# A change to a kernel

A Trainium2 kernel in raw Bass. Each change is traced through the code before it is run; then its result is given, and at the end why.

## The inputs

The reference program's inputs, by name, type and shape:

~~~text
x: float32 [8, 128, 512]
itok_B_1_7: int32 [8]
itok_Bx16_0_63: int32 [8, 16]
itok_B_207_1644: int32 [8]
L0_cond_weight: float32 [512, 512]
L0_cond_bias: float32 [512]
L0_cond_lora_a_weights: float32 [8, 16, 512]
L0_cond_lora_b_weights: float32 [8, 512, 16]
L0_cond_scaling_factors: float32 [8]
L0_attn_w_qkv: float32 [768, 512]
L0_attn_b_qkv: float32 [768]
L0_attn_w_dense: float32 [512, 512]
L0_attn_b_dense: float32 [512]
L0_cond2_Wq: float32 [4096, 512]
L0_cond2_Wk: float32 [1024, 512]
L0_cond2_Wv: float32 [1024, 512]
L0_cond2_Wo: float32 [512, 4096]
L0_cond2_q_norm_w: float32 [128]
L0_cond2_k_norm_w: float32 [128]
L0_cond2_k_cache: float32 [64, 32, 8, 128]
L0_cond2_v_cache: float32 [64, 32, 8, 128]
L0_ffn_W: float32 [512, 512]
L0_ffn_b: float32 [512]
L0_ffn_A: float32 [64, 512]
L0_ffn_B: float32 [512, 64]
L0_ffn_gate_w: float32 [4, 512]
L0_ffn_gate_b: float32 [4]
~~~

## The kernel

This version passes the check below. Parts that the changes do not touch are left out, as marked.

~~~python
from contextlib import ExitStack
import numpy as np
import concourse.bass as bass
from concourse import mybir
ALU = mybir.AluOpType
ACT = mybir.ActivationFunctionType
AX = mybir.AxisListType
F32 = mybir.dt.float32
F32R = mybir.dt.float32r
BF16 = mybir.dt.bfloat16
I32 = mybir.dt.int32
P = 128
B, S, D = 8, 128, 512
KT = D // P
H1, G1, D1 = 32, 8, 16
# ... lines 16 to 18 left out
G, REP, HD = 8, 4, 128
PAGES, PSIZE, NPP = 64, 32, 16
L = PSIZE * NPP
LT = L // P
NT = LT + 1
QKV2 = (REP + 2) * HD
SCALE2 = 1.0 / float(np.sqrt(HD))
# ... lines 26 to 33 left out
MASKED = -1e30
# ... lines 35 to 38 left out
def wait(eng, sem, value):
    if isinstance(value, int) and value <= 0:
        return
    eng.wait_ge(sem, value)
# ... lines 43 to 51 left out
def phase1(nc, ctx, t, x1t_h, x1t_l, ident, consts, raw, raw_in, x1_dram, kv_dram, pages, gathered, ps):
    with ExitStack() as memory:
        sb = lambda n, s, d=F32: memory.enter_context(nc.sbuf_tensor("a_" + n, s, d))
        sem = lambda n: ctx.enter_context(nc.semaphore("a_" + n))
        SC, PT, M0, M1, M2 = (0, 1, 2, 3), 4, 5, 6, 7
        ROWS = 32
# ... lines 58 to 74 left out
        sin = sb("sin", [P, D1])
# ... lines 76 to 82 left out
        sm = sb("sm", [P, 2, 4, P])
        pr = sb("pr", [P, 4, 4, P])
        pt = sb("pt", [P, 2, 8, 4, P])
        vz = sb("vz", [P, 2, G1, 2, D1])
# ... lines 87 to 89 left out
        causal = sb("causal", [P, P])
        blocks = sb("blocks", [P, 2])
# ... lines 92 to 99 stand in the diff
        la_in, lb_in, b_cond_in, kv_in = sem("la_in"), sem("lb_in"), sem("b_cond_in"), sem("kv_in")
        wc_in = [sem(f"wc_in{o}") for o in range(KT)]
# ... lines 102 to 104 left out
        low_ps, low_sb, yt_ps, yt_sb = sem("low_ps"), sem("low_sb"), sem("yt_ps"), sem("yt_sb")
        q_ps, kv_ps, qkv_sb = sem("q_ps"), sem("kv_ps"), sem("qkv_sb")
# ... lines 107 to 113 stand in the diff
        de_ps, xb_sb, x1_sb, x1_out = sem("de_ps"), sem("xb_sb"), sem("x1_sb"), sem("x1_out")
        xt_ps, xh_sb, xl_sb = sem("xt_ps"), sem("xh_sb"), sem("xl_sb")
# ... lines 116 to 125 left out
        rest = ((blocks, "blocks"), (causal, "causal"), (wd, "wd"), (b_dense, "b_dense"))
        def run_sync(sp, ahead):
# ... lines 128 to 176 left out
        def run_tensor(pe, ahead):
            def low_rank(a):
# ... lines 179 to 182 left out
                for k in range(KT):
                    mm = pe.matmul(ps[:, M0, 0:P], la[:, k], xt[:, k], start=k == 0, stop=k == KT - 1)
                mm.then_inc(low_ps, 1)
            def cond(a):
# ... lines 187 to 190 left out
                for o in range(KT):
# ... lines 192 to 196 left out
                    mm = pe.matmul(ps[:, M1, o * P:(o + 1) * P], lb[:, o * P:(o + 1) * P], low[:], start=False, stop=True)
                mm.then_inc(yt_ps, 1)
            def project_q(a):
# ... lines 200 to 203 left out
                for k in range(KT):
                    mm = pe.matmul(ps[:, M2, :], yt[:, k], wq[:, k, 0:D], start=k == 0, stop=k == KT - 1)
                mm.then_inc(q_ps, 1)
            def project_kv(a):
# ... lines 208 to 210 left out
                for k in range(KT):
                    mm = pe.matmul(ps[:, M1, 0:QKV1 - D], yt[:, k], wq[:, k, D:], start=k == 0, stop=k == KT - 1)
                mm.then_inc(kv_ps, 1)
            def turn_k(a):
# ... lines 215 to 217 left out
                for k in range(KT):
                    mm = pe.transpose(ps[:, M2, k * P:(k + 1) * P], flat[:, k * P:(k + 1) * P], ident[:])
                mm.then_inc(kt_ps, 1)
            def turn_q(a):
                pe.wait_ge(rope_done, a + 1)
                for k in range(KT):
                    mm = pe.transpose(ps[:, M1, k * P:(k + 1) * P], qr[:, k * P:(k + 1) * P], ident[:])
                mm.then_inc(qt_ps, 1)
            def scores(b, half):
# ... lines 227 to 230 left out
                for k in (2 * half, 2 * half + 1):
                    cols = slice(k % 2 * 2 * P, (k % 2 + 1) * 2 * P)
                    for r in range(4):
                        rows = slice(ROWS * r, ROWS * (r + 1))
                        mm = pe.matmul(ps[:, SC[r], cols], qt[rows, k], bd[rows, k].rearrange("p j s -> p (j s)"),
# ... lines 236 to 238 left out
            def turn_probs(b, c):
                pe.wait_ge(pn_sb, 8 * b + c + 1)
                wait(pe, pt_sb[(c + 1) % 2], 4 * b + (c + 1) // 2)
                for j in range(4):
                    mm = pe.transpose(ps[:, PT, j * P:(j + 1) * P], pr[:, c % 4, j], ident[:])
                mm.then_inc(pt_ps, 1)
            def context(b):
# ... lines 246 to 253 left out
                for half in range(2):
                    for pair in range(2):
                        for r in range(4):
                            mm = pe.matmul(ps[ROWS * r:ROWS * (r + 1), bank, 2 * P * pair:2 * P * (pair + 1)],
# ... lines 258 to 260 left out
                mm.then_inc(pv_done, 1)
            def dense(d):
# ... lines 263 to 268 left out
                for k in range(KT):
                    mm = pe.matmul(ps[:, M0, :], cxt[:, k], wd[:, k], start=k == 0, stop=k == KT - 1)
                mm.then_inc(de_ps, 1)
            def turn_x1(d):
                pe.wait_ge(x1_sb, d + 1)
                for k in range(KT):
                    mm = pe.transpose(ps[:, M0, k * P:(k + 1) * P], x1[:, d % 2, k * P:(k + 1) * P], ident[:])
                mm.then_inc(xt_ps, 1)
            project_next_q, project_next_kv, turn_next_q, turn_next_k, next_scores = ahead
            def slot(b):
                if inside(b - 1):
                    turn_probs(b - 1, 6)
                if b == LAST + 1:
                    pe.wait_ge(masked, 8 * B)
# ... lines 283 to 333 left out
        def run_scalar(act, ahead):
            def low_out(a):
# ... lines 336 to 339 left out
                act.activation(low[:], ps[:, M0, 0:P], ACT.Copy, scale=chosen[:, a:a + 1]).then_inc(low_sb, 1)
            def y_out(a):
# ... lines 342 to 345 left out
                wait(act, q_ps, a)
                for o in range(KT):
                    op = act.activation(yt[:, o], ps[:, M1, o * P:(o + 1) * P], ACT.Identity, bias=b_cond[:, o:o + 1])
                op.then_inc(yt_sb, 1)
            def qt_out(a):
                act.wait_ge(qt_ps, a + 1)
# ... lines 352 to 363 stand in the diff
                wait(act, pv_done, b - 1)
                act.activation(pt[:, b % 2, c].rearrange("p j s -> p (j s)"), ps[:, PT, :], ACT.Copy).then_inc(pt_sb[1], 1)
# ... lines 366 to 372 left out
            next_q_weights, next_kv_weights, next_squares, next_kv, next_queries, next_cache_keys, next_keys, next_cache_values = ahead
            def slot(b):
                if inside(b + 1):
                    low_out(b + 1)
                if inside(b):
                    exponent(b, 0)
                    exponent(b, 1)
# ... lines 380 to 440 left out
        def run_vector(dve, ahead):
            def choose_adapters():
# ... lines 443 to 445 left out
                dve.tensor_scalar(chosen[:], adapter_f[:], which[:, 0:1], ls[:, 0:1], ALU.is_equal, ALU.mult).then_inc(chosen_sb, 1)
            def kv_out(a):
# ... lines 448 to 450 left out
                dve.tensor_tensor(qkv[:, D:], ps[:, M1, 0:QKV1 - D], b_qkv[:, D:], ALU.add).then_inc(qkv_sb, 1)
            def q_out(a):
                if a == 0:
                    dve.wait_ge(qkv_in, 16 * QKV_LOADS)
                dve.wait_ge(q_ps, a + 1)
                wait(dve, rope_ab, a)
                wait(dve, v_sb, a)
                dve.tensor_tensor(qkv[:, 0:D], ps[:, M2, :], b_qkv[:, 0:D], ALU.add).then_inc(qkv_sb, 1)
            def rope_of_first():
# ... lines 460 to 463 left out
                dve.tensor_tensor(rope_b[:, :, 0:half], qk[:, :, half:], over(sin[:, 0:half], NQK), ALU.mult).then_inc(rope_first, 1)
            def rope_sum(a):
# ... lines 466 to 470 left out
                dve.tensor_tensor(qr[:], rope_a[:, 0:H1].rearrange("p h d -> p (h d)"),
                                  rope_b[:, 0:H1].rearrange("p h d -> p (h d)"), ALU.add)
                shape = [P, G1, 4, D1]
                dve.tensor_tensor(kr[:], rope_a[:, H1:].unsqueeze(2).broadcast_to(shape),
                                  rope_b[:, H1:].unsqueeze(2).broadcast_to(shape), ALU.add).then_inc(rope_done, 1)
            def keys_out(a):
# ... lines 477 to 479 left out
                wait(dve, sc_ps, 8 * a)
                for j in range(2):
                    op = dve.tensor_scalar(bd[:, :, j], ps[:, M2, :].rearrange("p (k s) -> p k s", s=P), blocks[:, j:j + 1], None, ALU.mult)
                op.then_inc(bd_sb, 1)
            def mask(b, c):
                dve.wait_ge(sc_ps, 8 * b + c + 1)
                wait(dve, exp_done, 8 * b + c - 1)
# ... lines 487 to 497 stand in the diff
                dve.tensor_copy(pt[:, b % 2, c].rearrange("p j s -> p (j s)"), ps[:, PT, :]).then_inc(pt_sb[0], 1)
            def invert(b, c):
                dve.wait_ge(exp_done, 8 * b + c + 1)
                heads = slice(4 * c, 4 * c + 4)
                dve.reciprocal(ri[:, heads], rs[:, heads]).then_inc(ri_sb, 1)
            def residual(d):
# ... lines 504 to 507 left out
                dve.tensor_tensor(x1[:, d % 2], ps[:, M0, :], xb[:, d % 2], ALU.add).then_inc(x1_sb, 1)
            def x1_rest(d):
# ... lines 510 to 516 stand in the diff
                    mask(b, 3)
                    invert(b, 0)
# ... lines 519 to 524 left out
                if b == LAST:
                    next_low_weights(0, 2)
                    next_low_weights(0, 3)
# ... lines 528 to 531 left out
                if b == LAST:
                    next_low_kv_weights(0)
# ... lines 534 to 545 left out
                if b == LAST:
                    next_products(Item(0, 0))
# ... lines 548 to 552 left out
                    rope_sum(b + 1)
                if inside(b):
# ... lines 555 to 561 stand in the diff
                    residual(b - 1)
                if b == LAST:
                    next_values(Item(0, 0))
# ... lines 565 to 573 left out
                if b == LAST:
                    next_queries(Item(0, 0))
# ... lines 576 to 587 left out
        def run_gpsimd(pool, ahead):
            def rope(a):
# ... lines 590 to 596 left out
                pool.tensor_tensor(rope_b[:, :, half:], qk[:, :, 0:half], over(sin[:, half:], NQK), ALU.mult).then_inc(rope_ab, 1)
# ... lines 598 to 605 left out
            def normalize(b, c):
                pool.wait_ge(ri_sb, 8 * b + c + 1)
                pool.tensor_tensor(pr[:, c % 4], pr[:, c % 4], wide(ri[:, 4 * c:4 * c + 4], P), ALU.mult).then_inc(pn_sb, 1)
            def with_bias(b):
# ... lines 610 to 613 left out
                pool.tensor_tensor(xb[:, b % 2], xin[:], b_dense[:], ALU.add).then_inc(xb_sb, 1)
            next_q_weights, next_kv_weights, next_queries, next_rms, next_keys, next_cache_keys, next_cache_values = ahead
# ... lines 616 to 653 left out
def tables(nc, ctx, memory, t, consts):
    mask_row, cw, sw = consts
    sb = lambda n, s, d=F32: memory.enter_context(nc.sbuf_tensor("t_" + n, s, d))
    sem = lambda n: ctx.enter_context(nc.semaphore("t_" + n))
    lens = sb("lens", [P, B], I32)
    lenf = sb("lenf", [P, B])
    key_row = sb("key_row", [P, NT * P])
    token = sb("token", [P, 1])
    inv = sb("inv", [P, HD // 2])
    norms = sb("norms", [P, 2, HD])
# ... lines 664 to 675 left out
    def load_key_row(sp):
        sp.dma_start(key_row[:], t["key_row"]).then_inc(key_row_in, 16)
    done = [0]
    def then(dve, op):
        done[0] += 1
        op.then_inc(step, 1)
        dve.wait_ge(step, done[0])
    def table_angles(dve):
        dve.wait_ge(loaded, 16 * len(loads))
        then(dve, dve.tensor_copy(lenf[:], lens[:]))
        then(dve, dve.tensor_scalar(pos[:], lenf[:], token[:, 0:1], None, ALU.add))
        then(dve, dve.tensor_tensor(angle[:], wide(pos[:], HD // 2), over(inv[:], B), ALU.mult))
        then(dve, dve.tensor_scalar(turns[:], angle[:], 1.0 / (2 * np.pi), 12582912.0, ALU.mult, ALU.add))
        then(dve, dve.tensor_scalar(turns[:], turns[:], 12582912.0, None, ALU.subtract))
        for part in TWO_PI:
            then(dve, dve.scalar_tensor_tensor(out=angle[:], in0=turns[:], scalar=-part, in1=angle[:], op0=ALU.mult, op1=ALU.add))
        then(dve, dve.tensor_scalar(angle[:], angle[:], 3.1415925, -3.1415925, ALU.min, ALU.max))
# ... lines 693 to 705 stand in the diff
        dve.tensor_tensor(cw[:, :, kind, 0:h], cosine[:], over(lo, B), ALU.mult)
        dve.tensor_tensor(cw[:, :, kind, h:], cosine[:], over(hi, B), ALU.mult)
        dve.tensor_tensor(sw[:, :, kind, 0:h], minus_sine[:], over(hi, B), ALU.mult)
        dve.tensor_tensor(sw[:, :, kind, h:], sine[:], over(lo, B), ALU.mult)
    def table_sines(act):
        act.wait_ge(step, 9)
        act.activation(sine[:], angle[:], ACT.Sin).then_inc(sines, 1)
        act.activation(half_sine[:], angle[:], ACT.Sin, scale=0.5).then_inc(sines, 1)
    return load_tables, load_key_row, table_angles, table_masks, table_cosines, table_products, table_sines
def phase2_consts(nc, ctx):
    sb = lambda n, s, d: ctx.enter_context(nc.sbuf_tensor(n, s, d))
    return (sb("mask_row", [P, B, NT * P], BF16),
            sb("cw", [P, B, 2, HD], F32), sb("sw", [P, B, 2, HD], F32))
class Item:
    def __init__(self, g, b):
        self.g, self.b = (g, b) if b < B else (g + 1, b - B)
        self.n = self.g * B + self.b
    def ahead(self, k):
        return Item(self.g, self.b + k)
    def before(self):
        if isinstance(self.n, int) and self.n == 0:
            return None
        return Item(self.g, self.b - 1) if self.b else Item(self.g - 1, B - 1)
# ... lines 729 to 735 stand in the diff
    DONE = G * B
# ... lines 737 to 743 left out
    HT, LT = 6, 7
# ... lines 745 to 772 left out
    def load(sp):
        sp.wait_ge(wql_sb, KT * (G + 1))
        sp.wait_ge(wkvl_sb, G + 1)
        sp.dma_start(bt, t["bt"]).then_inc(weights_in, 16)
        sp.dma_start(b_ffn, t["b_ffn"]).then_inc(weights_in, 16)
        sp.wait_ge(qab_sb, DONE)
        sp.wait_ge(kab_sb, DONE)
# ... lines 780 to 787 left out
    def turn(pe, b):
        wait(pe, htl_sb, b)
        if b == 0:
            pe.wait_ge(qtl_sb, DONE)
        pe.wait_ge(h_sb, REP * (DONE - B + b + 1))
        for i in range(KT):
            mm = pe.transpose(ps[:, HT, i * P:(i + 1) * P], hacc[:, b, i * P:(i + 1) * P], ident[:])
        mm.then_inc(ht_ps, 1)
    def product(pe, b, place, cols, closed):
        h, l = ht_h[b % 2], ht_l[b % 2]
        for i in range(KT):
            pe.matmul(place, h[:, i], w_h[:, i, cols], start=i == 0, stop=False)
            pe.matmul(place, h[:, i], w_l[:, i, cols], start=False, stop=False)
            mm = pe.matmul(place, l[:, i], w_h[:, i, cols], start=False, stop=closed and i == KT - 1)
        return mm
    def gate(pe, b):
        pe.wait_ge(htl_sb, b + 1)
        if b == 0:
            pe.wait_ge(wql_sb, KT * (G + 1))
# ... lines 807 to 820 stand in the diff
    def low_rank(pe, b):
        pe.wait_ge(low_sb, b + 1)
        if b == 0:
            pe.wait_ge(pl_sb, len(BY_PE) * DONE)
        pe.transpose(lowt_of(b), flat(low[:, b % 2]), ident[:]).then_inc(lowt_ps, 1)
    def add_low_rank(pe, b):
# ... lines 827 to 829 left out
        for cols in (slice(0, CUT), slice(CUT, D)):
            pe.matmul(rows_of(b)[:, cols], lowt[:, b % 2], bt_h[:, cols], start=False, stop=False)
            mm = pe.matmul(rows_of(b)[:, cols], lowt[:, b % 2], bt_l[:, cols], start=False, stop=cols.stop == D)
        mm.then_inc(done_ps, 1)
# ... lines 834 to 865 left out
    def choose(dve, b):
# ... lines 867 to 870 left out
        dve.tensor_tensor(sc[:, k], gate_of(b)[:, 0:NR], b_gate[:], ALU.add).then_inc(sc_sb, 1)
# ... lines 872 to 874 left out
        dve.scalar_tensor_tensor(out=weight[:, k], in0=sc[:, k], scalar=top[:, k:k + 1], in1=first[:],
                                 op0=ALU.is_ge, op1=ALU.mult).then_inc(weight_sb, 1)
# ... lines 877 to 891 left out
    def finish(dve, b):
        dve.wait_ge(done_ps, b + 1)
        dve.tensor_tensor(hacc[:, b], rows_of(b), hacc[:, b], ALU.add).then_inc(y_sb, 1)
# ... lines 895 to 905 left out
    def prepare(pool):
# ... lines 907 to 909 left out
        for b in range(B):
            pool.wait_ge(ht_ps, b + 1)
            pool.tensor_tensor(hacc[:, b], x1[b], b_ffn, ALU.add).then_inc(xb_sb, 1)
    return ((load_small, load, store), (turn, gate, rest, low_rank, batches), (h_out, split_b, rows_act),
            (h_rest, choose, rows_dve), prepare)
def phase2(nc, t, x1t_h, x1t_l, ident, consts, raw, raw_in, half, kv_dram, x1_dram, out, pages, gathered, ps, first_stage):
    mask_row, cw, sw = consts
    with ExitStack() as ctx:
        sb = lambda n, s, d=F32: ctx.enter_context(nc.sbuf_tensor("b_" + n, s, d))
        sem = lambda n: ctx.enter_context(nc.semaphore("b_" + n))
        (sync_first, tensor_first, scalar_first, vector_first, gpsimd_first), (xl_sb, x1_out) = first_stage
        SC, PT, OT, SM, PJQ, PJK = 0, 2, 4, 5, 6, 7
        OUT = (SM, OT, OT, SM)
        NK = NT * P
        CUT = NK // 2
        LEAD = 512 - CUT
# ... lines 926 to 935 left out
        rstd = sb("rstd", [P, 4, REP + 1])
# ... lines 937 to 943 stand in the diff
        wo_h, wo_l = sb("wo_h", [P, REP, D], F32R), sb("wo_l", [P, REP, D], F32R)
# ... lines 945 to 948 left out
        ck_in, cv_in = sem("ck_in"), sem("cv_in")
# ... lines 950 to 962 stand in the diff
        oh_sb, ol_sb, h_sb = sem("oh_sb"), sem("ol_sb"), sem("h_sb")
        flat_ps = ps[:].rearrange("p a b -> p (a b)")
        score_row = flat_ps[:, SC * 512 + LEAD:SC * 512 + LEAD + NK]
        turned_row = flat_ps[:, PT * 512:PT * 512 + NK].rearrange("p (i s) -> p i s", s=P)
        def slots(eng, slot):
            def head(g):
                for b in range(B):
                    m = Item(g, b)
                    one, two = m.ahead(1), m.ahead(2)
                    slot(m, one if one.exists() else None, two if two.exists() else None, m.before())
# ... lines 973 to 979 left out
            return W3 - D if isinstance(g, int) and g == G else QKV2 - D
# ... lines 981 to 987 stand in the diff
        def by_tile(ap):
# ... lines 989 to 993 left out
        def _(sp):
            def chunk(g, c):
                if c < KT:
                    wait(sp, wol_sb, KT * (g - 1) + c + 1)
                else:
                    wait(sp, wql_sb, KT * (g + 1))
                    wait(sp, wkvl_sb, g + 1)
# ... lines 1001 to 1061 left out
        def _(pe):
# ... lines 1063 to 1066 left out
            def project(m, bank, cols, done):
                if m.g == 0:
                    pe.wait_ge(xl_sb, m.b + 1)
                for k in range(KT):
                    if m.b == 0 and done is q_ps:
                        pe.wait_ge(wql_sb, KT * (m.g + 1) if m.g == 0 else KT * m.g + k + 1)
                    mm = three(ps[:, bank, 0:cols.stop - cols.start], (x1t_h[:, m.b, k], x1t_l[:, m.b, k]),
                               (w_h[:, k, cols], w_l[:, k, cols]), k == 0, k == KT - 1)
                mm.then_inc(done, 1)
            def project_q(m):
                wait(pe, qtl_sb, m.n)
                project(m, PJQ, slice(0, REP * HD), q_ps)
            def project_kv(m):
                wait(pe, knl_sb, m.n)
                if m.b == 0:
                    pe.wait_ge(wkvl_sb, m.g + 1)
# ... lines 1083 to 1088 stand in the diff
            def turn_new(m):
                pe.wait_ge(kr_sb, m.n + 1)
                pe.transpose(ps[:, PJK, 0:P], ka[:], ident[:]).then_inc(kn_ps, 1)
            def scores(m, h):
                k = m.b % 2
                if h == 0:
# ... lines 1095 to 1101 stand in the diff
                mm.then_inc(sc_ps, 1)
            def turn_probs(m, h):
                pe.wait_ge(exp_sb, REP * m.n + h + 1)
                wait(pe, pl_sb, len(BY_PE) * m.n + BY_PE.index(h))
                for i in range(NT):
                    mm = pe.transpose(turned_row[:, i], pf[:, h % 2, i * P:(i + 1) * P], ident[:])
                mm.then_inc(pt_ps, 1)
# ... lines 1109 to 1111 left out
            def values_of_highs(m):
                wait(pe, h_sb, REP * m.n - 1)
                pe.wait_ge(vcl_sb, m.n + 1)
                pe.wait_ge(ph_sb, len(BY_PE) * (m.n + 1))
# ... lines 1116 to 1122 stand in the diff
                for h, l, i in value_pairs(m):
                    mm = pe.matmul(ps[:, OT, :], h, p_l[:, i], start=False, stop=i == LT)
                mm.then_inc(pv_ps, 1)
            def out(m, h):
                if h == 0:
# ... lines 1128 to 1135 stand in the diff
                three(ps[:, OUT[h], :], (o_h[:, tile], o_l[:, tile]), (wo_h[:, h], wo_l[:, h])).then_inc(wo_ps, 1)
            turn_rows, gate_rows, rest_rows, low_rows, batches = pe_ffn
            def slot(m, one, two, last):
                before = last.before() if last else None
# ... lines 1140 to 1143 left out
                if one:
                    turn_q(one)
                scores(m, 2)
                if last:
                    values_of_highs(last)
                scores(m, 3)
                if last:
                    values_of_lows(last)
# ... lines 1152 to 1178 left out
            values_of_highs(end)
            values_of_lows(end)
            low_rows(pe, 0)
            for h in range(REP):
                out(end, h)
            batches(pe)
        @block.scalar
        def _(act):
            def q_weights(g, c):
                if c == 0:
                    wait(act, q_ps, B * g)
                act.wait_ge(raw_in[c], 16 * (2 * g + 1))
                act.activation(w_h[:, c, 0:D], raw[:, c, 0:D], ACT.Copy).then_inc(wqh_sb, 1)
            def kv_weights(g):
                wait(act, k_ps, B * g)
                cols = slice(D, D + kv_width(g))
# ... lines 1195 to 1201 stand in the diff
                wait(act, rstd_sb, m.n)
                for h in range(REP):
                    op = act.activation(squares_out[:, h], ps[:, PJQ, h * P:(h + 1) * P], ACT.Square, accum_out=ss[:, h:h + 1])
                op.then_inc(qsq_sb, 1)
            def new_kv(m):
                act.wait_ge(k_ps, m.n + 1)
                wait(act, rstd_sb, m.n)
                act.activation(squares_out[:, REP], ps[:, PJK, 0:HD], ACT.Square, accum_out=ss[:, REP:REP + 1]).then_inc(ksq_sb, 1)
                wait(act, pv_ps, m.n - 3)
                act.activation(vn_h[:, m.b % 4], ps[:, PJK, HD:2 * HD], ACT.Copy).then_inc(vnh_sb, 1)
            def queries(m):
                act.wait_ge(qt_ps, m.n + 1)
                wait(act, sc_ps, REP * (m.n - 1))
                act.activation(qt_h[:, m.b % 2], ps[:, PJQ, :], ACT.Copy).then_inc(qth_sb, 1)
            def cache_keys(m):
                act.wait_ge(ck_in, 16 * (m.n + 1))
                wait(act, sc_ps, REP * (m.n - 1))
                act.activation(kt_h[:, m.b % 2, 0:L], ck[:], ACT.Copy).then_inc(kch_sb, 1)
            def new_keys(m):
                act.wait_ge(kn_ps, m.n + 1)
                act.activation(kt_h[:, m.b % 2, L:], ps[:, PJK, 0:P], ACT.Copy).then_inc(knh_sb, 1)
            def cache_values(m):
                act.wait_ge(cv_in, 16 * LT * (m.n + 1))
                wait(act, pv_ps, m.n - 1)
                act.activation(v_h[:, m.b % 2], cv[:], ACT.Copy).then_inc(vch_sb, 1)
            def turned_by_dve(h):
                return sum(other <= h for other in BY_DMA)
# ... lines 1229 to 1235 stand in the diff
                else:
                    wait(act, blk_sb, len(BY_DMA) * m.n + turned_by_dve(h - 2))
# ... lines 1238 to 1253 stand in the diff
                act.wait_ge(pv_ps, m.n + 1)
                wait(act, wo_ps, REP * m.n)
                act.activation(o_h[:], ps[:, OT, :], ACT.Copy).then_inc(oh_sb, 1)
            h_out, split_b, rows_act = act_ffn
            def slot(m, one, two, last):
                if m.n == 0:
                    exponent(m, 0)
                if one:
# ... lines 1262 to 1305 stand in the diff
            rows_act(act)
# ... lines 1307 to 1313 stand in the diff
                sines = sw[:, m.b, 0].rearrange("p (t d) -> p t d", t=2).unsqueeze(1).broadcast_to([P, REP, 2, HD // 2])
                dve.tensor_tensor(halves(rb[:], REP), swapped(q, REP), sines, ALU.mult).then_inc(qab_sb, 1)
            def new_values(m):
# ... lines 1317 to 1320 left out
                dve.tensor_tensor(ka[:], k, cw[:, m.b, 1], ALU.mult)
                turned = k.rearrange("p (t d) -> p t d", t=2)[:, ::-1, :]
                dve.tensor_tensor(kb[:].rearrange("p (t d) -> p t d", t=2), turned,
                                  sw[:, m.b, 1].rearrange("p (t d) -> p t d", t=2), ALU.mult).then_inc(kab_sb, 1)
            def queries(m):
                dve.wait_ge(qth_sb, m.n + 1)
                dve.tensor_tensor(qt_l[:, m.b % 2], ps[:, PJQ, :], qt_h[:, m.b % 2], ALU.subtract).then_inc(qtl_sb, 1)
# ... lines 1328 to 1346 stand in the diff
            def turn_blocks(m, h):
                d = BY_DMA.index(h)
                if m.n == 0:
                    dve.wait_ge(x1_out, 16 * B)
                dve.wait_ge(exp_sb, REP * m.n + h + 1)
                wait(dve, blk_out[d], 16 * m.n)
# ... lines 1353 to 1358 stand in the diff
                dve.wait_ge(oh_sb, m.n + 1)
                dve.tensor_tensor(o_l[:], ps[:, OT, :], o_h[:], ALU.subtract).then_inc(ol_sb, 1)
            def accumulate(m, h):
                dve.wait_ge(wo_ps, REP * m.n + h + 1)
                if h == 0:
                    dve.wait_ge(ri_sb, m.n + 1)
                wait(dve, h_sb, REP * m.n + h)
                hold(dve)
                share = ri[:, m.b % 2, h:h + 1]
                if m.g == 0 and h == 0:
                    dve.tensor_scalar(hacc[:, m.b], ps[:, OUT[h], :], share, None, ALU.mult).then_inc(h_sb, 1)
                    return
                dve.scalar_tensor_tensor(out=hacc[:, m.b], in0=ps[:, OUT[h], :], scalar=share, in1=hacc[:, m.b],
                                         op0=ALU.mult, op1=ALU.add).then_inc(h_sb, 1)
# ... lines 1373 to 1415 stand in the diff
                dve.wait_ge(wqh_sb, KT * g + c + 1)
                dve.tensor_tensor(w_l[:, c, 0:D], raw[:, c, 0:D], w_h[:, c, 0:D], ALU.subtract).then_inc(wql_sb, 1)
            def low_kv_weights(g):
# ... lines 1419 to 1425 stand in the diff
            accumulate(end.before(), 3)
            choose(dve, 0)
            h_rest(dve, 2)
            invert(end)
            output(end)
            for h in range(REP):
                accumulate(end, h)
            rows_dve(dve)
        @block.gpsimd
        def _(pool):
            def q_weights(g, cs):
                for c in cs:
                    pool.wait_ge(wqh_sb, KT * g + c + 1)
                    pool.tensor_tensor(w_l[:, c, 0:D], raw[:, c, 0:D], w_h[:, c, 0:D], ALU.subtract).then_inc(wql_sb, 1)
            def kv_weights(g):
                pool.wait_ge(wkvh_sb, g + 1)
                cols = slice(D, D + kv_width(g))
                pool.tensor_tensor(w_l[:, :, cols], raw[:, :, cols], w_h[:, :, cols], ALU.subtract).then_inc(wkvl_sb, 1)
            def out_weights(g, c):
                pool.wait_ge(woh_sb, KT * g + c + 1)
                pool.tensor_tensor(wo_l[:, c], raw[:, c, 0:D], wo_h[:, c], ALU.subtract).then_inc(wol_sb, 1)
            def rms(m):
                pool.wait_ge(ksq_sb, m.n + 1)
                wait(pool, exp_sb, REP * (m.n - 3))
                hold(pool)
                r = rstd[:, m.b % 4]
                pool.tensor_scalar(r, ss[:], 1.0 / HD, EPS, ALU.mult, ALU.add).then_inc(ms_sb, 1)
                pool.wait_ge(ms_sb, m.n + 1)
                pool.tensor_tensor(r, r, half[:], ALU.pow).then_inc(rstd_sb, 1)
            def rope_queries(m):
                pool.wait_ge(qab_sb, m.n + 1)
                pool.tensor_tensor(ra[:], ra[:], rb[:], ALU.add).then_inc(qr_sb, 1)
            def rope_keys(m):
                pool.wait_ge(kab_sb, m.n + 1)
                pool.wait_ge(rstd_sb, m.n + 1)
                pool.tensor_tensor(ka[:], ka[:], kb[:], ALU.add).then_inc(kab2_sb, 1)
                pool.wait_ge(kab2_sb, m.n + 1)
                hold(pool)
                pool.tensor_scalar(ka[:], ka[:], rstd[:, m.b % 4, REP:REP + 1], None, ALU.mult).then_inc(kr_sb, 1)
            def cache_values(m):
                pool.wait_ge(vch_sb, m.n + 1)
                pool.tensor_tensor(v_l[:, m.b % 2], cv[:], v_h[:, m.b % 2], ALU.subtract).then_inc(vcl_sb, 1)
            def cache_keys(m):
                pool.wait_ge(kch_sb, m.n + 1)
                pool.tensor_tensor(kt_l[:, m.b % 2, 0:L], ck[:], kt_h[:, m.b % 2, 0:L], ALU.subtract).then_inc(kcl_sb, 1)
# ... lines 1471 to 1505 stand in the diff
    kv_dram = nc.dram_tensor("kv_of_batch", [B, G, NPP, 2 * HD * PSIZE], F32).ap()
    with ExitStack() as ctx:
        sb = lambda n, s, d=F32: ctx.enter_context(nc.sbuf_tensor(n, s, d))
# ... lines 1509 to 1513 left out
        ps = ctx.enter_context(nc.psum_tensor("ps", [P, 8, 512], F32))
# ... lines 1515 to 1582 left out
~~~

## The check

Each version is built for the chip and then run in the instruction-level simulator with its race detector on. The run must end, and the outputs must be finite and agree with the reference within bounds. A version can fail by a data race, a semaphore race, a deadlock, NaN or inf, wrong values, a read of memory that it has not written, or a refusal by the build. The simulator fills memory that was never written with NaN and refuses most reads of bytes that still belong to an earlier tile.

## Change 1, to the kernel above

~~~diff
--- before.py
+++ after.py
@@ -92,8 +92,7 @@
         xin = sb("xin", [P, D])
         xb = sb("xb", [P, 2, D])
         x1 = sb("x1", [P, 2, D])
-        mx = sb("mx", [P, H1])
-        nb = sb("nb", [P, H1])
+        mn = sb("mn", [P, H1])
         rs = sb("rs", [P, H1])
         ri = sb("ri", [P, H1])
         scrap = sb("scrap", [P, 2 * D1])
@@ -107,7 +106,7 @@
         rope_ab, rope_done, v_sb = sem("rope_ab"), sem("rope_done"), sem("v_sb")
         rope_first = sem("rope_first")
         qt_ps, kt_ps, qt_sb, bd_sb = sem("qt_ps"), sem("kt_ps"), sem("qt_sb"), sem("bd_sb")
-        sc_ps, masked, bias_sb, exp_done = sem("sc_ps"), sem("masked"), sem("bias_sb"), sem("exp_done")
+        sc_ps, masked, exp_done = sem("sc_ps"), sem("masked"), sem("exp_done")
         pt_ps, pv_done = sem("pt_ps"), sem("pv_done")
         pt_sb = [sem("pt_sb_dve"), sem("pt_sb_act")]
         ri_sb, pn_sb, cxt_sb, zero_sb = sem("ri_sb"), sem("pn_sb"), sem("cxt_sb"), sem("zero_sb")
@@ -352,12 +351,12 @@
                 wait(act, sc_ps, 8 * a)
                 act.activation(qt[:].rearrange("p k s -> p (k s)"), ps[:, M1, :], ACT.Copy).then_inc(qt_sb, 1)
             def exponent(b, c):
-                act.wait_ge(bias_sb, 8 * b + c + 1)
+                act.wait_ge(masked, 8 * b + c + 1)
                 wait(act, pt_ps, 8 * b + c - 3)
                 for j in range(4):
                     h = 4 * c + j
-                    op = act.activation(pr[:, c % 4, j], sm[:, c % 2, j], ACT.Exp, bias=nb[:, h:h + 1],
-                                        scale=1.0 / D1, accum_out=rs[:, h:h + 1])
+                    op = act.activation(pr[:, c % 4, j], sm[:, c % 2, j], ACT.Exp, bias=mn[:, h:h + 1],
+                                        scale=-1.0, accum_out=rs[:, h:h + 1])
                 op.then_inc(exp_done, 1)
             def probs_out(b, c):
                 act.wait_ge(pt_ps, 8 * b + c + 1)
@@ -487,11 +486,9 @@
                 hold(dve)
                 for j in range(4):
                     h = 4 * c + j
-                    op = dve.tensor_tensor_reduce(sm[:, c % 2, j], ps[:, SC[c % 4], j * P:(j + 1) * P], causal[:], 1.0, MASKED,
-                                                  ALU.add, ALU.max, mx[:, h:h + 1])
+                    op = dve.tensor_tensor_reduce(sm[:, c % 2, j], ps[:, SC[c % 4], j * P:(j + 1) * P], causal[:], -1.0 / D1, -MASKED,
+                                                  ALU.add, ALU.min, mn[:, h:h + 1])
                 op.then_inc(masked, 1)
-                dve.wait_ge(masked, 8 * b + c + 1)
-                dve.tensor_scalar(nb[:, 4 * c:4 * c + 4], mx[:, 4 * c:4 * c + 4], -1.0 / D1, None, ALU.mult).then_inc(bias_sb, 1)
             def probs_out(b, c):
                 dve.wait_ge(pt_ps, 8 * b + c + 1)
                 wait(dve, pv_done, b - 1)
@@ -510,7 +507,7 @@
                 dve.wait_ge(xh_sb, d + 1)
                 dve.tensor_tensor(x1t_l[:, bass.ds(d, 1)].rearrange("p b k s -> p (b k s)"), ps[:, M0, :],
                                   x1t_h[:, bass.ds(d, 1)].rearrange("p b k s -> p (b k s)"), ALU.subtract).then_inc(xl_sb, 1)
-            next_products, next_values, next_queries, next_keys, next_maxima, next_low_weights, next_low_kv_weights = ahead
+            next_products, next_values, next_queries, next_keys, next_minima, next_low_weights, next_low_kv_weights = ahead
             def slot(b):
                 if inside(b):
                     mask(b, 2)
@@ -555,7 +552,7 @@
                     mask(b, 7)
                     invert(b, 5)
                 if b == LAST + 1:
-                    next_maxima(Item(0, 0), 0)
+                    next_minima(Item(0, 0), 0)
                 if b == LAST + 1:
                     next_products(Item(0, 1))
                 if inside(b - 1):
@@ -693,13 +690,13 @@
     def table_masks(dve, batches):
         dve.wait_ge(key_row_in, 16)
         for b in batches:
-            dve.tensor_scalar(mask_row[:, b], key_row[:], lenf[:, b:b + 1], MASKED, ALU.is_ge, ALU.mult)
+            dve.tensor_scalar(mask_row[:, b], key_row[:], lenf[:, b:b + 1], -MASKED, ALU.is_ge, ALU.mult)
     def table_cosines(dve):
         dve.wait_ge(sines, 2)
         then(dve, dve.tensor_tensor(cosine[:], half_sine[:], half_sine[:], ALU.mult))
         then(dve, dve.tensor_scalar(cosine[:], cosine[:], -2.0, 1.0, ALU.mult, ALU.add))
         then(dve, dve.tensor_scalar(minus_sine[:], sine[:], -1.0, None, ALU.mult))
-        then(dve, dve.tensor_scalar(norms[:, 0], norms[:, 0], SCALE2, None, ALU.mult))
+        then(dve, dve.tensor_scalar(norms[:, 0], norms[:, 0], -SCALE2, None, ALU.mult))
     def table_products(dve, kind):
         h = HD // 2
         lo, hi = norms[:, kind, 0:h], norms[:, kind, h:]
@@ -729,7 +726,7 @@
     def exists(self):
         return not (isinstance(self.g, int) and self.g >= G)
 def phase3(nc, ctx, t, ident, w_h, w_l, x1t_l, cw, sw, raw, hacc, x1_dram, out, ps, x1_out,
-           k_ps, qab_sb, kab_sb, wql_sb, wkvl_sb, qtl_sb, knl_sb, mx_sb, pl_sb, h_sb):
+           k_ps, qab_sb, kab_sb, wql_sb, wkvl_sb, qtl_sb, knl_sb, mn_sb, pl_sb, h_sb):
     sb = lambda n, s, d=F32: ctx.enter_context(nc.sbuf_tensor("c_" + n, s, d))
     sem = lambda n: ctx.enter_context(nc.semaphore("c_" + n))
     NX = NR + MAXR
@@ -807,14 +804,14 @@
             pe.wait_ge(wkvl_sb, G + 1)
             pe.wait_ge(knl_sb, DONE)
         if b == 1:
-            pe.wait_ge(mx_sb, REP * DONE)
+            pe.wait_ge(mn_sb, REP * DONE)
         if b == 2:
             pe.wait_ge(h_sb, REP * DONE)
         wait(pe, y_sb, b - 2)
         product(pe, b, second_of(b), slice(CUT, W3), True).then_inc(gl_ps, 1)
     def rest(pe, b):
         if b == 0:
-            pe.wait_ge(mx_sb, REP * DONE)
+            pe.wait_ge(mn_sb, REP * DONE)
         if b == 1:
             pe.wait_ge(pl_sb, len(BY_PE) * DONE)
         product(pe, b, first_of(b), slice(0, CUT), False).then_inc(f_ps, 1)
@@ -937,7 +934,7 @@
         v_h, v_l = sb("v_h", [P, 2, LT, HD], F32R), sb("v_l", [P, 2, LT, HD], F32R)
         sm = sb("sm", [P, 2, NK])
         pf = sb("pf", [P, 2, NK])
-        mx, nb = sb("mx", [P, 2, REP]), sb("nb", [P, 2, REP])
+        mn = sb("mn", [P, 2, REP])
         rs, ri = sb("rs", [P, 2, REP]), sb("ri", [P, 2, REP])
         p_h, p_l = sb("p_h", [P, NT, REP * P], F32R), sb("p_l", [P, NT, REP * P], F32R)
         o_h, o_l = sb("o_h", [P, REP * P], F32R), sb("o_l", [P, REP * P], F32R)
@@ -950,13 +947,13 @@
         wqh_sb, wql_sb, wkvh_sb, wkvl_sb = sem("wqh_sb"), sem("wql_sb"), sem("wkvh_sb"), sem("wkvl_sb")
         woh_sb, wol_sb = sem("woh_sb"), sem("wol_sb")
         k_ps, q_ps, qt_ps, kn_ps = sem("k_ps"), sem("q_ps"), sem("qt_ps"), sem("kn_ps")
-        sc_ps, pt_ps, pv_ps, wo_ps = sem("sc_ps"), sem("pt_ps"), sem("pv_ps"), sem("wo_ps")
+        sc_ps, pt_ps, pvh_ps, pv_ps, wo_ps = sem("sc_ps"), sem("pt_ps"), sem("pvh_ps"), sem("pv_ps"), sem("wo_ps")
         qsq_sb, ksq_sb, vnh_sb, vnl_sb = sem("qsq_sb"), sem("ksq_sb"), sem("vnh_sb"), sem("vnl_sb")
         ms_sb, rstd_sb = sem("ms_sb"), sem("rstd_sb")
         qab_sb, qr_sb, kab_sb, kab2_sb, kr_sb = sem("qab_sb"), sem("qr_sb"), sem("kab_sb"), sem("kab2_sb"), sem("kr_sb")
         qth_sb, qtl_sb, kch_sb, kcl_sb = sem("qth_sb"), sem("qtl_sb"), sem("kch_sb"), sem("kcl_sb")
         knh_sb, knl_sb, vch_sb, vcl_sb = sem("knh_sb"), sem("knl_sb"), sem("vch_sb"), sem("vcl_sb")
-        mx_sb, nb_sb, exp_sb, ri_sb = sem("mx_sb"), sem("nb_sb"), sem("exp_sb"), sem("ri_sb")
+        mn_sb, exp_sb, ri_sb = sem("mn_sb"), sem("exp_sb"), sem("ri_sb")
         ph_sb, pl_sb = sem("ph_sb"), sem("pl_sb")
         blk_sb, blk_out, moved_in = sem("blk_sb"), [sem(f"blk_out{h}") for h in BY_DMA], [sem(f"moved_in{h}") for h in BY_DMA]
         mh_sb, ml_sb = sem("mh_sb"), sem("ml_sb")
@@ -981,7 +978,7 @@
         end = Item(G - 1, B - 1)
         sp_ffn, pe_ffn, act_ffn, dve_ffn, pool_ffn = phase3(
             nc, ctx, t, ident, w_h, w_l, x1t_l, cw, sw, raw, hacc, x1_dram, out, ps, x1_out,
-            k_ps, qab_sb, kab_sb, wql_sb, wkvl_sb, qtl_sb, knl_sb, mx_sb, pl_sb, h_sb)
+            k_ps, qab_sb, kab_sb, wql_sb, wkvl_sb, qtl_sb, knl_sb, mn_sb, pl_sb, h_sb)
         blocks_dram = nc.dram_tensor("blocks_of_probs", [len(BY_DMA), P, NK], F32).ap()
         def by_quadrant(ap):
             return ap.rearrange("p (c t j) -> p c t j", c=LT, j=QUAD)
@@ -1083,6 +1080,7 @@
                 project(m, PJK, slice(REP * HD, QKV2), k_ps)
             def turn_q(m):
                 pe.wait_ge(qr_sb, m.n + 1)
+                pe.wait_ge(qsq_sb, m.n + 1)
                 for h in range(REP):
                     mm = pe.transpose(ps[:, PJQ, h * P:(h + 1) * P], ra[:, h], ident[:])
                 mm.then_inc(qt_ps, 1)
@@ -1095,7 +1093,7 @@
                     pe.wait_ge(qtl_sb, m.n + 1)
                     pe.wait_ge(kcl_sb, m.n + 1)
                     pe.wait_ge(knl_sb, m.n + 1)
-                wait(pe, mx_sb, REP * m.n + h)
+                wait(pe, mn_sb, REP * m.n + h)
                 q = slice(h * P, (h + 1) * P)
                 for bank, place, keys in ((SC, slice(LEAD, 512), slice(0, CUT)), (SC + 1, slice(0, CUT), slice(CUT, NK))):
                     mm = three(ps[:, bank, place], (qt_h[:, k, q], qt_l[:, k, q]), (kt_h[:, k, keys], kt_l[:, k, keys]))
@@ -1116,7 +1114,8 @@
                 pe.wait_ge(mh_sb, len(BY_DMA) * (m.n + 1))
                 for h, l, i in value_pairs(m):
                     pe.matmul(ps[:, OT, :], h, p_h[:, i], start=i == 0, stop=False)
-                    pe.matmul(ps[:, OT, :], l, p_h[:, i], start=False, stop=False)
+                    mm = pe.matmul(ps[:, OT, :], l, p_h[:, i], start=False, stop=False)
+                mm.then_inc(pvh_ps, 1)
             def values_of_lows(m):
                 pe.wait_ge(pl_sb, len(BY_PE) * (m.n + 1))
                 pe.wait_ge(ml_sb, len(BY_DMA) * (m.n + 1))
@@ -1128,8 +1127,9 @@
                     if m.n == 0:
                         pe.wait_ge(xl_sb, B)
                     pe.wait_ge(ol_sb, m.n + 1)
-                    pe.wait_ge(wol_sb, KT * (m.g + 1))
                     wait(pe, h_sb, REP * m.n)
+                if m.b == 0:
+                    pe.wait_ge(wol_sb, KT * m.g + h + 1)
                 if h == 2:
                     pe.wait_ge(h_sb, REP * m.n + 2)
                 tile = slice(h * P, (h + 1) * P)
@@ -1195,7 +1195,7 @@
                 act.activation(w_h[:, :, cols], raw[:, :, cols], ACT.Copy).then_inc(wkvh_sb, 1)
             def out_weights(g, c):
                 act.wait_ge(raw_in[c], 16 * (2 * g + 2))
-                wait(act, wo_ps, REP * B * g)
+                wait(act, wo_ps, REP * (B * g - 1) + c + 1)
                 act.activation(wo_h[:, c], raw[:, c, 0:D], ACT.Copy).then_inc(woh_sb, 1)
             def squares(m):
                 act.wait_ge(q_ps, m.n + 1)
@@ -1229,7 +1229,7 @@
             def turned_by_pe(h):
                 return sum(other <= h for other in BY_PE)
             def exponent(m, h):
-                act.wait_ge(nb_sb, REP * m.n + h + 1)
+                act.wait_ge(mn_sb, REP * m.n + h + 1)
                 if h < 2:
                     wait(act, blk_sb, len(BY_DMA) * (m.n - 1) + turned_by_dve(h + 2))
                     wait(act, pt_ps, len(BY_PE) * (m.n - 1) + turned_by_pe(h + 2))
@@ -1238,16 +1238,16 @@
                     wait(act, pt_ps, len(BY_PE) * m.n + turned_by_pe(h - 2))
                 if h == 0:
                     wait(act, ri_sb, m.n - 1)
-                act.activation(pf[:, h % 2], sm[:, h % 2], ACT.Exp, bias=nb[:, m.b % 2, h:h + 1],
-                               scale=rstd[:, m.b % 4, h:h + 1], accum_out=rs[:, m.b % 2, h:h + 1]).then_inc(exp_sb, 1)
+                act.activation(pf[:, h % 2], sm[:, h % 2], ACT.Exp, bias=mn[:, m.b % 2, h:h + 1],
+                               scale=-1.0, accum_out=rs[:, m.b % 2, h:h + 1]).then_inc(exp_sb, 1)
             def high(m, h):
                 act.wait_ge(pt_ps, len(BY_PE) * m.n + BY_PE.index(h) + 1)
-                wait(act, pv_ps, m.n)
+                wait(act, pvh_ps, m.n)
                 act.activation(p_h[:, :, h * P:(h + 1) * P], turned_row, ACT.Copy).then_inc(ph_sb, 1)
             def high_moved(m, h):
                 d = BY_DMA.index(h)
                 act.wait_ge(moved_in[d], 16 * LT * (m.n + 1))
-                wait(act, pv_ps, m.n)
+                wait(act, pvh_ps, m.n)
                 act.activation(blocks_of(p_h[:, :, h * P:(h + 1) * P]), moved[:, d].rearrange("p (a t j) -> p a t j", a=LT, j=QUAD),
                                ACT.Copy).then_inc(mh_sb, 1)
             def output(m):
@@ -1262,44 +1262,46 @@
                     new_kv(one)
                 if last:
                     high(last, 3)
-                    high_moved(last, 1)
                 exponent(m, 1)
                 if m.n == end.n:
                     h_out(act, 1)
                 if one:
                     queries(one)
                 if m.b == 6:
-                    kv_weights(m.g + 1)
-                if m.b == 1:
-                    out_weights(m.g, 0)
-                    out_weights(m.g, 1)
+                    q_weights(m.g + 1, 2)
+                    q_weights(m.g + 1, 3)
                 if one:
                     cache_keys(one)
-                exponent(m, 2)
                 if m.b == 1:
                     out_weights(m.g, 2)
                     out_weights(m.g, 3)
-                exponent(m, 3)
+                exponent(m, 2)
+                if m.b == 6:
+                    kv_weights(m.g + 1)
+                high_moved(m, 0)
                 if last:
                     output(last)
+                exponent(m, 3)
                 high(m, 2)
                 if one:
                     new_keys(one)
                     cache_values(one)
-                high_moved(m, 0)
+                high_moved(m, 1)
                 if m.n == end.n - 1:
                     h_out(act, 0)
                 if two:
                     squares(two)
+                if m.b == 0:
+                    out_weights(m.g, 0)
+                    out_weights(m.g, 1)
                 if m.b == 5:
-                    for c in range(KT):
-                        q_weights(m.g + 1, c)
+                    q_weights(m.g + 1, 0)
+                    q_weights(m.g + 1, 1)
                 if one:
                     exponent(one, 0)
             scalar_first(act, (q_weights, kv_weights, squares, new_kv, queries, cache_keys, new_keys, cache_values))
             slots(act, slot)
             high(end, 3)
-            high_moved(end, 1)
             h_out(act, 2)
             split_b(act)
             output(end)
@@ -1307,7 +1309,7 @@
         @block.vector
         def _(dve):
             def rope_products(m):
-                dve.wait_ge(qsq_sb, m.n + 1)
+                dve.wait_ge(q_ps, m.n + 1)
                 wait(dve, qt_ps, m.n)
                 q = ps[:, PJQ, :]
                 dve.tensor_tensor(ra[:], q.rearrange("p (h d) -> p h d", h=REP), over(cw[:, m.b, 0], REP), ALU.mult)
@@ -1328,19 +1330,13 @@
             def new_keys(m):
                 dve.wait_ge(knh_sb, m.n + 1)
                 dve.tensor_tensor(kt_l[:, m.b % 2, L:], ps[:, PJK, 0:P], kt_h[:, m.b % 2, L:], ALU.subtract).then_inc(knl_sb, 1)
-            def maxima(m, h):
-                k = m.b % 2
+            def minima(m, h):
                 dve.wait_ge(sc_ps, REP * m.n + h + 1)
+                dve.wait_ge(rstd_sb, m.n + 1)
                 wait(dve, exp_sb, REP * m.n + h - 1)
                 hold(dve)
-                dve.tensor_tensor_reduce(sm[:, h % 2], score_row, mask_row[:, m.b], 1.0, MASKED, ALU.add, ALU.max,
-                                         mx[:, k, h:h + 1]).then_inc(mx_sb, 1)
-            def bias(m, h):
-                k = m.b % 2
-                dve.wait_ge(rstd_sb, m.n + 1)
-                dve.wait_ge(mx_sb, REP * m.n + h + 1)
-                dve.scalar_tensor_tensor(out=nb[:, k, h:h + 1], in0=mx[:, k, h:h + 1], scalar=-1.0,
-                                         in1=rstd[:, m.b % 4, h:h + 1], op0=ALU.mult, op1=ALU.mult).then_inc(nb_sb, 1)
+                dve.tensor_tensor_reduce(sm[:, h % 2], score_row, mask_row[:, m.b], rstd[:, m.b % 4, h:h + 1], -MASKED, ALU.add, ALU.min,
+                                         mn[:, m.b % 2, h:h + 1]).then_inc(mn_sb, 1)
             def invert(m):
                 dve.wait_ge(exp_sb, REP * (m.n + 1))
                 dve.reciprocal(ri[:, m.b % 2], rs[:, m.b % 2]).then_inc(ri_sb, 1)
@@ -1353,6 +1349,7 @@
                 dve.transpose(by_quadrant(blk[:, d]), by_tile(pf[:, h % 2])).then_inc(blk_sb, 1)
             def low(m, h):
                 dve.wait_ge(ph_sb, len(BY_PE) * m.n + BY_PE.index(h) + 1)
+                wait(dve, pv_ps, m.n)
                 cols = slice(h * P, (h + 1) * P)
                 dve.tensor_tensor(p_l[:, :, cols], turned_row, p_h[:, :, cols], ALU.subtract).then_inc(pl_sb, 1)
             def output(m):
@@ -1373,43 +1370,37 @@
             h_rest, choose, rows_dve = dve_ffn
             def slot(m, one, two, last):
                 before = last.before() if last else None
-                if m.n == 0:
-                    bias(m, 0)
                 turn_blocks(m, 0)
-                maxima(m, 1)
-                bias(m, 1)
+                minima(m, 1)
                 if before:
                     accumulate(before, 2)
                 if one:
                     new_values(one)
                 if last:
                     low(last, 3)
-                maxima(m, 2)
-                bias(m, 2)
+                minima(m, 2)
+                turn_blocks(m, 1)
                 if before:
                     accumulate(before, 3)
                 if m.n == end.n:
                     h_rest(dve, 1)
                 if one:
                     queries(one)
-                turn_blocks(m, 1)
-                maxima(m, 3)
-                bias(m, 3)
+                minima(m, 3)
                 if last:
+                    output(last)
                     invert(last)
-                    output(last)
                 low(m, 2)
                 if one:
                     new_keys(one)
-                if last:
-                    accumulate(last, 0)
                 if m.n == end.n - 1:
                     h_rest(dve, 0)
                 if two:
                     rope_products(two)
+                if last:
+                    accumulate(last, 0)
                 if one:
-                    maxima(one, 0)
-                    bias(one, 0)
+                    minima(one, 0)
                 if last:
                     accumulate(last, 1)
             def low_weights(g, c):
@@ -1419,7 +1410,7 @@
                 dve.wait_ge(wkvh_sb, g + 1)
                 cols = slice(D, D + kv_width(g))
                 dve.tensor_tensor(w_l[:, :, cols], raw[:, :, cols], w_h[:, :, cols], ALU.subtract).then_inc(wkvl_sb, 1)
-            vector_first(dve, (rope_products, new_values, queries, new_keys, maxima, low_weights, low_kv_weights))
+            vector_first(dve, (rope_products, new_values, queries, new_keys, minima, low_weights, low_kv_weights))
             slots(dve, slot)
             accumulate(end.before(), 2)
             low(end, 3)
@@ -1471,35 +1462,37 @@
             def low_moved(m, h):
                 d = BY_DMA.index(h)
                 pool.wait_ge(mh_sb, len(BY_DMA) * m.n + d + 1)
+                wait(pool, pv_ps, m.n)
                 pool.tensor_tensor(blocks_of(p_l[:, :, h * P:(h + 1) * P]), moved[:, d].rearrange("p (a t j) -> p a t j", a=LT, j=QUAD),
                                    blocks_of(p_h[:, :, h * P:(h + 1) * P]), ALU.subtract).then_inc(ml_sb, 1)
             def slot(m, one, two, last):
                 if one:
                     rms(one)
                     rope_keys(one)
-                if last:
-                    low_moved(last, 1)
-                if m.b == 1:
-                    out_weights(m.g, 0)
-                    out_weights(m.g, 1)
+                if m.b == 6:
+                    q_weights(m.g + 1, range(2, KT))
                 if one:
                     cache_keys(one)
-                    cache_values(one)
                 if m.b == 1:
                     out_weights(m.g, 2)
                     out_weights(m.g, 3)
                 if m.b == 6:
                     kv_weights(m.g + 1)
                 low_moved(m, 0)
+                if one:
+                    cache_values(one)
+                low_moved(m, 1)
                 if two:
                     rope_queries(two)
+                if m.b == 0:
+                    out_weights(m.g, 0)
+                    out_weights(m.g, 1)
                 if m.b == 5:
-                    q_weights(m.g + 1, range(KT))
+                    q_weights(m.g + 1, range(2))
             pool.memset(half[:], -0.5).then_inc(const_sb, 1)
             pool.wait_ge(const_sb, 1)
             gpsimd_first(pool, (q_weights, kv_weights, rope_queries, rms, rope_keys, cache_keys, cache_values))
             slots(pool, slot)
-            low_moved(end, 1)
             pool_ffn(pool)
 def build_program(nc, t, out):
     x1_dram = nc.dram_tensor("x1", [B, S, D], F32).ap()
~~~

### Trace

**Step 1. Hunks in order.**
- Phase 1 buffers: `mx`, `nb` become one `mn` [P,8]; `bias_sb` goes.
- Phase 1 `exponent` waits `masked`, with bias `mn` and scale -1.0. `mask` uses scale -1/16, initial +1e30 and `min`.
- `maxima` is renamed `minima` in the hand-over.
- Tables: `mask_row` becomes +1e30 where masked; `norms[:, 0]` is scaled by -SCALE2.
- Phase 3: `mx_sb` becomes `mn_sb`.
- Phase 2 buffers: `mn` [P,2,4]; `nb_sb` goes, `pvh_ps` comes.
- PE: `turn_q` also waits `qsq_sb`; highs increment `pvh_ps`; `out` waits for `wol_sb` per h at b == 0.
- ACT: `out_weights` waits `wo_ps` per c; `exponent` is changed; `high` and `high_moved` wait `pvh_ps`; the slot is reordered.
- DVE: `rope_products` waits `q_ps`; `minima` takes `rstd` as scale; `low` waits `pv_ps`; the slot is reordered.
- Pool: `low_moved` waits `pv_ps`; the slot is reordered.

**Step 2. Signs.** Phase 1 keeps `causal`, whose filling is left out. If the scale multiplies the sum, sm = -(s+causal)/16, mn = -max, and `scale=-1.0, bias=mn` gives exp(s'-max). Masked entries give exp(-6e28) = 0. In phase 2, cw and sw of kind 0 both derive from the negated `norms[:, 0]`, so scores come out as -s. `(score + 1e30)*rstd` stays positive and huge where masked, and mn = -max*rstd. A negative scale with unchanged `causal`, and a positive scale with a positive mask, both fit (a+b)*scale. The reading in0*scale+in1 would break phase 1; the printed lines do not state the builtin's rule. The initial 1e30 is harmless under `min`, and fp32 and bf16 both hold it.

**Step 3. Operand legality.** `rstd[:, m.b % 4, h:h + 1]` is fp32 [P,1] in SBUF. Only `score_row` is a PSUM tensor input, so the one-PSUM-tensor limit holds. The Trainium skill (VectorE: DVE Perf Modes) allows a [P,1] operand as a scalar. Whether the builder takes an AP at this argument is not printed.

**Step 4. Removed phase 1 waits.** `dve.wait_ge(masked, 8b+c+1)` protected mx for the bias instruction, which is gone. ACT now waits `masked` at that value, incremented by the last of four in-order DVE instructions. Overwriting mn in mask(b+1,c) follows `exp_done` ≥ 8(b+1)+c-1, which covers exponent(b,c). sm parity keeps its two-deep wait.

**Step 5. rstd, sm, mn in phase 2.** minima(m,h) waits `rstd_sb` ≥ n+1. At (0,0) it now sits in phase 1's slot LAST+1. Can that block? It already waits `sc_ps` ≥ 1; scores(0,0) wait `knl_sb` ≥ 1, which needs rope_keys(0), itself waiting `rstd_sb` ≥ 1. The new wait adds no dependency. rms(n) overwrites row n%4 after `exp_sb` ≥ 4(n-3), meaning all exponents of n-4, each after its minima. mn row n%2 follows exp(m,h-2), long past item n-2.

**Step 6. p_h under `pvh_ps`.** Lows read `h` (v_h) and `p_l`, not p_h. high(m) waits for n increments, so highs(n-1) are complete. PE matmuls complete in program order, so the increment on the last `l` matmul covers all. Does p_h have other readers? low(n-1,h) on DVE: high(n,2) needs turn_probs(n,2), which waits `pl_sb` ≥ 2n, both lows of n-1. high(n,3) needs turn_probs(n,3), which comes later. low_moved(n-1,d) on Pool reads p_h and `moved[:, d]`. high_moved(n,d) waits `moved_in[d]`, whose DMA overwrites that same `moved[:, d]` and so must follow the Pool read; its issue line is left out.

**Step 7. p_l.** It lost the transitive wait through `high`. `low` and `low_moved` now both carry `wait(..., pv_ps, m.n)`, so lows(n-1) have finished reading. At n=0 the wait is skipped; at n=63 it asks for 63, reached by lows(62).

**Step 8. Deadlock, middle slot m.** DVE: turn_blocks 0, minima 1, low(last,3), minima 2, turn_blocks 1, minima 3, output(last), low(m,2). ACT: high(last,3), exp 1, exp 2, high_moved(m,0), output(last), exp 3, high(m,2), high_moved(m,1). high_moved(m,0) needs highs(last): their inputs are high(last,3), already issued by ACT, `mh_sb` from slot m-1 and accumulate(m-2,2), early in DVE's slot. output(last) needs lows(last), after scores(m,3), which need minima 2 only. Lows need `pl_sb` 2n (low(last,3), early) and `ml_sb` 2n (low_moved(last,1), now in Pool's slot m-1). minima 3 needs exp 1. exp 3 needs turn_blocks 1, earlier than minima 3. low(m,2) needs `pv_ps` = n, satisfied by lows(last). exponent(one,0) needs `ri_sb` ≥ n: invert(last) is in DVE's slot. No cycle in the printed lines; Sync's order is left out.

**Step 9. Weights.** out_weights(g,c) waits `wo_ps` ≥ 4(8g-1)+c+1, exactly out(8g-1,c), the last reader of wo_h[:,c] and wo_l[:,c]. For g=0 and c=3 that is 0, which `wait` skips. out((g,0),h) waits `wol_sb` ≥ 4g+h+1; items b>0 follow on the same queue. Chunks 0 and 1 move to the end of b=0. They need out(last,1), which depends on ol_sb and on accumulate(before,3), both earlier on DVE. q_weights chunk 0, at b=5, still carries the q_ps ≥ 8(g+1) wait before chunks 1 to 3. Projection waits per k at (g,0), so chunks 2 and 3 at b=6 are covered. raw chunks 2 and 3 are read before kv_weights.

**Step 10. PJQ.** `rope_products` now waits only `q_ps` and `qt_ps`. ACT `squares` reads bank 6 after the same `q_ps`. Nothing orders these two reads. PE overwriting is covered: `turn_q` waits both `qr_sb` and `qsq_sb`, and project_q waits `qtl_sb`. The Trainium skill (PSUM — Partial Sum Buffer) says ScalarE-read with VectorE-read on one bank × quadrant raises PSUM_COLLISION on the chip. Whether the race detector counts two reads as a conflict is not shown. As a memory race, two reads do not conflict. This is the main exposure.

**Step 11. invert after output, and the end.** accumulate(last,0) still follows invert(last) and waits `ri_sb`. ri row parity differs from the accumulates of `before`. high_moved(end,1) and low_moved(end,1) leave the tails because they now sit in slot 63 itself; counts reach 128. Phase 3's waits on `mn_sb` ≥ 256 match 4·64. Buffers after mn shift 32 bytes in each phase, and the aliasing lines are left out. Semaphores fall by one net.

**Step 12. Weighing.** The signs, overwrites and semaphore counts all close. The riskiest new access is DVE reading PJQ beside ACT's squares: its overwrite is closed by `pe.wait_ge(qsq_sb, m.n + 1)`, while the read-read bank overlap stays open. It would be a B if the checker counts reads. Next come the scale's meaning and its AP form. The forecast is a pass, with B as the chief alternative.

Verdict before the run: it passes the check (chance of passing: 69 in 100).

### Result

The version failed with a data race.

~~~text
PsumBankConflict: PSUM bank conflict (core 0): DVE READ(ps) and the earlier Activation READ(ps) both use PSUM bank 6, partitions 0-31, and nothing orders them: the earlier instruction is Activation instruction #353 and engine DVE is only synchronized with Activation instructions through #345.
Prior Instruction I-13265 : ACT Activation out=[dt.float32@b_squares_out_set+384:[[640, 128], [1, 128]], dt.float32@b_ss_set+3:[[5, 128], [1, 1]]] in=[dt.float32@ps_set+3456:[[4096, 128], [1, 128]], 0, 1, 0] func=ActivationFunctionType.Square  update:S[b_qsq_sb]++1
Current Instruction I-17821 : DVE TensorTensor wait:S[b_q_ps]>=1 out=[dt.float32@b_ra_set:[[512, 128], [1, 512]]] in=[dt.float32@ps_set+3072:[[4096, 128], [1, 512]], dt.float32@cw_set:[[2048, 128], [0, 4], [1, 128]]] op=AluOpType.mult 
~~~

## Trying a fix

Step 10 named this read-read overlap on PJQ. The current DVE instruction waits `b_q_ps` >= 1 and reads `ps` from 3072; the prior Activation Square, #353, reads from 3456: bank 6, `squares` h = 3, item 0. DVE knows only #345. Restoring the `qsq_sb` wait in `rope_products` supplies the order.

~~~diff
--- before.py
+++ after.py
@@ -1310,5 +1310,5 @@
         def _(dve):
             def rope_products(m):
-                dve.wait_ge(q_ps, m.n + 1)
+                dve.wait_ge(qsq_sb, m.n + 1)
                 wait(dve, qt_ps, m.n)
                 q = ps[:, PJQ, :]
~~~

The increment of `qsq_sb` sits on the last of the four Squares, so every read of bank 6 by the Squares precedes the DVE read, and `qsq_sb` implies `q_ps`. In a middle slot `squares(two)` needs nothing that DVE issues after `rope_products(two)`, so no cycle appears. The wait in `turn_q` becomes redundant but harmless. The run stopped at item 0, so a later overlap, the order of the left-out Sync loads, or the reduce's scale and signs may still fail. Chance of passing: 77 in 100.

The patched version passed the check.

The pass confirms that the order `qsq_sb` gives satisfies the detector; the patched version was not run on a chip. The patch cures the fault: all four Squares end before the first VectorE read. It takes back one line and gives up letting `rope_products` start before or beside the Squares. The added `pe.wait_ge(qsq_sb, m.n + 1)` in `turn_q` now repeats an order that `qr_sb` carries and could go. No run tested any one of the other hunks alone.

## Why change 1 failed

The deciding rule is in the message and in the Trainium skill (PSUM — Partial Sum Buffer): two engines that read one bank and quadrant need an order. Before the change, `dve.wait_ge(qsq_sb, m.n + 1)` gave it. That page measures ScalarE-read with VectorE-read raising PSUM_COLLISION on trn2, mostly with wrong data, so reads that overlap in time could give wrong values on a chip (this kernel was not run there).

The trace in hindsight. Step 10 found the exact pair and called it "the main exposure", but left it open with "As a memory race, two reads do not conflict" and called the checker's rule not shown; step 12 then forecast a pass. The check as printed does not say whether two reads count, but the PSUM page cited in that very step includes reads against reads, and the run reports the bank conflict as a data race.

The old line `dve.wait_ge(qsq_sb, m.n + 1)` was a further clue. Squares do not produce q, so apart from the order behind `q_ps` that it implies and from keeping TensorE's later overwrite behind the Squares, its visible effect was to keep the two readers apart. The change moved the overwrite part into `turn_q` and left the reader part with no replacement. Step 12 should have ranked this as the likely outcome, on item 0, since both sides wait for the same increment and no other wait orders them.

Step 2's open question about the scale is settled for this check: the patched version keeps `-1.0 / D1` and the `rstd` operand and passes. The same holds for step 3's doubt about the AP form.

Two sizes in the trace are wrong, though neither decided the run. Step 1 gives phase 1's `mn` as [P,8], but `H1` is 32, so it is [P,32]. Step 11's shift of 32 bytes therefore holds only in phase 2; in phase 1 dropping one such fp32 buffer removes 128 bytes per partition.

To carry over. When a wait on one reader's semaphore is replaced by a wait on the producer's, check whether two engines can now read the same PSUM bank and quadrant together; on trn2 two such reads by ScalarE and VectorE collide when they overlap in time, so they need an order even though neither writes.
